# Residual add and fp8 quantisation steps reassigned among TensorE, VectorE, ScalarE and GpSimd in the attention phase

A Trainium2 kernel in raw Bass, reviewed for correctness before it was run.

## The reference

~~~python
import numpy as np
import jax
import jax.numpy as jnp
def _softmax(x, axis=-1):
    return jax.nn.softmax(x, axis=axis)
def _gelu(x):
    return jax.nn.gelu(x, approximate=True)
def _silu(x):
    return jax.nn.silu(x)
def _sigmoid(x):
    return jax.nn.sigmoid(x)
def _layernorm(x, axis=-1, eps=1e-05):
    m = jnp.mean(x, axis=axis, keepdims=True)
    v = jnp.var(x, axis=axis, keepdims=True)
    return (x - m) / jnp.sqrt(v + eps)
def _scatter_add(tgt, idx, src, axis=0):
    return tgt.at[idx].add(src)
def _segment_sum(src, seg, n):
    return jax.ops.segment_sum(src, seg, n)
kernel_name = 'mk_xattn_ffn_d1_seqx_r4_3042fd'
def setup_inputs(seed: int=0):
    np.random.seed(seed)
    _w = jnp.asarray
    def _rec_inputs():
        import jax
        import jax.numpy as jnp
        _rk = jax.random.key(seed)
        x = -7.109e-05 + 0.9999 * jax.random.normal(jax.random.fold_in(_rk, 1), (4, 512, 512), jnp.float32)
        _lenS = 512 - jax.random.randint(jax.random.fold_in(_rk, 7), (4,), 0, max(1, 512 // 4) + 1, jnp.int32)
        _lenS2 = 512 - jax.random.randint(jax.random.fold_in(_rk, 8), (4,), 0, max(1, 512 // 4) + 1, jnp.int32)
        _ctx_2048P = jax.random.normal(jax.random.fold_in(_rk, 11), (4, 16, 512), jnp.float32)
        _ctx_2048c = jax.random.dirichlet(jax.random.fold_in(_rk, 511), 0.3 * jnp.ones((16,), jnp.float32), (4, 512))
        _ctx_2048t = jnp.einsum('bsk,bkd->bsd', _ctx_2048c, _ctx_2048P)
        _ctx_2048t = _ctx_2048t * jax.lax.rsqrt(jnp.mean(jnp.square(_ctx_2048t)) + 1e-12) * 0.953939
        ctx_2048 = -3.05549e-07 + 0.0199987 * (_ctx_2048t + 0.3 * jax.random.normal(jax.random.fold_in(_rk, 611), (4, 512, 512), jnp.float32))
        return (x, ctx_2048)
    x, ctx_2048 = _rec_inputs()
    def _L0_xattn_setup():
        import jax, jax.numpy as jnp
        import numpy as np
        FP8_MAX = 448.0
        ACT_EPS = 0.0001
        W_EPS = 1e-06
        BLK = 128
        def quant_dequant_act_1x128(x):
            E, M, K = x.shape
            xb = x.reshape(E, M, K // BLK, BLK)
            amax = jnp.max(jnp.abs(xb), axis=-1, keepdims=True)
            safe = jnp.maximum(amax, ACT_EPS)
            q = (xb * (FP8_MAX / safe)).astype(jnp.float8_e4m3fn)
            return (q.astype(jnp.float32) * (safe / FP8_MAX)).reshape(E, M, K)
        def quant_dequant_weight_128x128(w):
            E, N, K = w.shape
            wb = w.reshape(E, N // BLK, BLK, K // BLK, BLK)
            amax = jnp.max(jnp.abs(wb), axis=(2, 4), keepdims=True)
            safe = jnp.maximum(amax, W_EPS)
            q = (wb * (FP8_MAX / safe)).astype(jnp.float8_e4m3fn)
            return (q.astype(jnp.float32) * (safe / FP8_MAX)).reshape(E, N, K)
        key = jax.random.key(seed)
        kx, kw = jax.random.split(key)
        E, M, K, N = (8, 1024, 512, 512)
        x = jax.random.normal(kx, (E, M, K), dtype=jnp.float32)
        weight = jax.random.normal(kw, (E, N, K), dtype=jnp.float32) * 0.02
        return {'x': x, 'weight': weight}
    _L0_xattn_all = _L0_xattn_setup()
    _L0_xattn_in = {k: v for k, v in _L0_xattn_all.items() if k in ()}
    del _L0_xattn_all
    def _L0_ffn_setup():
        import jax, jax.numpy as jnp
        import numpy as np
        B, T, D = (4, 512, 512)
        E = 8
        K = 2
        F = 2048 // (E // 2)
        key = jax.random.key(seed)
        ks = jax.random.split(key, 5)
        s_in = 1.0 / np.sqrt(D)
        s_mid = 1.0 / np.sqrt(F)
        x = jax.random.normal(ks[0], (B, T, D), dtype=jnp.float32)
        Wr = jax.random.normal(ks[1], (D, E), dtype=jnp.float32) * s_in
        Wg = jax.random.normal(ks[2], (E, D, F), dtype=jnp.float32) * s_in
        Wu = jax.random.normal(ks[3], (E, D, F), dtype=jnp.float32) * s_in
        Wd = jax.random.normal(ks[4], (E, F, D), dtype=jnp.float32) * s_mid
        return {'x': x, 'Wr': Wr, 'Wg': Wg, 'Wu': Wu, 'Wd': Wd}
    _L0_ffn_all = _L0_ffn_setup()
    _L0_ffn_in = {k: v for k, v in _L0_ffn_all.items() if k in ('Wr', 'Wg', 'Wu', 'Wd')}
    del _L0_ffn_all
    return {'x': x, 'ctx_2048': ctx_2048, 'L0_ffn_Wr': _L0_ffn_in['Wr'], 'L0_ffn_Wg': _L0_ffn_in['Wg'], 'L0_ffn_Wu': _L0_ffn_in['Wu'], 'L0_ffn_Wd': _L0_ffn_in['Wd']}
def reference(x, ctx_2048, L0_ffn_Wr, L0_ffn_Wg, L0_ffn_Wu, L0_ffn_Wd):
    import jax
    import jax.numpy as jnp
    def _L0_xattn_ref(x, weight):
        import jax, jax.numpy as jnp
        import numpy as np
        FP8_MAX = 448.0
        ACT_EPS = 0.0001
        W_EPS = 1e-06
        BLK = 128
        def quant_dequant_act_1x128(x):
            E, M, K = x.shape
            xb = x.reshape(E, M, K // BLK, BLK)
            amax = jnp.max(jnp.abs(xb), axis=-1, keepdims=True)
            safe = jnp.maximum(amax, ACT_EPS)
            q = (xb * (FP8_MAX / safe)).astype(jnp.float8_e4m3fn)
            return (q.astype(jnp.float32) * (safe / FP8_MAX)).reshape(E, M, K)
        def quant_dequant_weight_128x128(w):
            E, N, K = w.shape
            wb = w.reshape(E, N // BLK, BLK, K // BLK, BLK)
            amax = jnp.max(jnp.abs(wb), axis=(2, 4), keepdims=True)
            safe = jnp.maximum(amax, W_EPS)
            q = (wb * (FP8_MAX / safe)).astype(jnp.float8_e4m3fn)
            return (q.astype(jnp.float32) * (safe / FP8_MAX)).reshape(E, N, K)
        xq = quant_dequant_act_1x128(x)
        wq = quant_dequant_weight_128x128(weight)
        return jnp.einsum('emk,enk->emn', xq, wq)
    def _L0_ffn_ref(x, Wr, Wg, Wu, Wd):
        import jax, jax.numpy as jnp
        import numpy as np
        B, T, D = (4, 512, 512)
        E = 8
        K = 2
        F = 2048 // (E // 2)
        probs = jax.nn.softmax(x @ Wr, axis=-1)
        topk_w, topk_idx = jax.lax.top_k(probs, K)
        topk_w = topk_w / jnp.sum(topk_w, axis=-1, keepdims=True)
        output = jnp.zeros_like(x)
        for i in range(E):
            sel = topk_idx == i
            w_i = jnp.sum(topk_w * sel.astype(x.dtype), axis=-1, keepdims=True)
            h = jax.nn.silu(x @ Wg[i]) * (x @ Wu[i])
            e_out = h @ Wd[i]
            output = output + w_i * e_out
        return output
    x = x + _L0_xattn_ref(_layernorm(x, axis=-1), ctx_2048)
    x = x + _L0_ffn_ref(_layernorm(x, axis=-1), L0_ffn_Wr, L0_ffn_Wg, L0_ffn_Wu, L0_ffn_Wd)
    return x
_drawn_inputs = setup_inputs
def setup_inputs(seed=0):
    import zlib
    import numpy as np
    out = dict(_drawn_inputs(seed))
    spreads = {}
    factors = {}
    for name, (base, spread) in spreads.items():
        noise = np.random.default_rng([zlib.crc32(name.encode()), seed]).standard_normal(out[name].shape)
        drawn = base * np.exp(spread * noise) if base else spread * noise
        out[name] = jnp.asarray(drawn.astype(out[name].dtype))
    for name, factor in factors.items():
        out[name] = (out[name] * factor).astype(out[name].dtype)
    return out
~~~

## The kernel before

This version passed the check below.

Parts that the change does not touch are left out, as marked.

~~~python
from contextlib import ExitStack
import concourse.bass as bass
from concourse import mybir
F32 = mybir.dt.float32
F32R = mybir.dt.float32r
BF16 = mybir.dt.bfloat16
I32 = mybir.dt.int32
U32 = mybir.dt.uint32
ALU = mybir.AluOpType
ACT = mybir.ActivationFunctionType
AX_X = mybir.AxisListType.X
ds = bass.ds
P = 128
B, S, D = 4, 512, 512
E, F, TOPK = 8, 512, 2
KC = D // P
TB = S // P
NT = B * TB
HB = TB // 2
LN_EPS = 1e-5
FP8_MAX, ACT_EPS, W_EPS = 448.0, 1e-4, 1e-6
CAP = B * S + P
ZROW = E * CAP
NTILE = (TOPK * B * S + E * (P - 1)) // P
NFULL = TOPK * B * S // P
FLIGHT = 8
T_PAR, T_WREADY, T_ROW, T_PAD, T_FREE, T_LAST, T_LOW, T_TILES, T_END = 0, 40, 80, 120, 128, 136, 138, 139, 140
EXP_MASK = 0x7F800000
MIN_NORMAL = 2.0 ** -6
ROUND_AT = 1.5 * 2.0 ** 20
class Chain:
    def __init__(self, eng, sem, per, i, before=0):
        self.eng, self.sem, self.per, self.start, self.n = eng, sem, per, before + i * per, 0
    def add(self, ins):
        ins.then_inc(self.sem, 1)
        self.n += 1
    def sync(self):
        self.eng.wait_ge(self.sem, self.start + self.n)
    def sync_alone(self, wait_alone):
        wait_alone(self.eng, self.sem, self.start + self.n)
    def link(self, ins):
        self.add(ins)
# ... lines 43 to 45 left out
def xattn_moe(nc, x, ctx_in, Wr, Wg, Wu, Wd, out):
    with ExitStack() as ctx:
        def sb(name, shape, dt):
            return ctx.enter_context(nc.sbuf_tensor(name, shape, dt))
        def sem(name):
            return ctx.enter_context(nc.semaphore(name))
# ... lines 52 to 79 left out
        NB = TB * KC
# ... lines 81 to 123 left out
        ps = [ctx.enter_context(nc.psum_tensor(f"ps{i}", [P, 512], F32)) for i in range(8)]
# ... lines 125 to 130 left out
        grouped = nc.dram_tensor("grouped", [ZROW + P, D], F32, kind="Internal").ap()
        results = nc.dram_tensor("results", [NTILE * P, D], F32, kind="Internal").ap()
# ... lines 133 to 135 left out
        x_loaded, ctx_loaded, wr_loaded = sem("x_loaded"), sem("ctx_loaded"), sem("wr_loaded")
        masks_ready, consts_ready, pool_set = sem("masks_ready"), sem("consts_ready"), sem("pool_set")
        dve_const = sem("dve_const")
        ctx_maxed, ctx_max_all, ctx_scaled = sem("ctx_maxed"), sem("ctx_max_all"), sem("ctx_scaled")
        x_scaled, ctx_quant, x_quant = sem("x_scaled"), sem("ctx_quant"), sem("x_quant")
        ln1_var, ln1_sd, ln1_ready, ln1_done = sem("ln1_var"), sem("ln1_sd"), sem("ln1_ready"), sem("ln1_done")
        ctx_magnified, ctx_biased, ctx_rounded, ctx_ready = sem("ctx_magnified"), sem("ctx_biased"), sem("ctx_rounded"), sem("ctx_ready")
        x_biased, x_rounded, xq_ready = sem("x_biased"), sem("x_rounded"), sem("xq_ready")
        cT_formed, cT_high, cT_low = sem("cT_formed"), sem("cT_high"), sem("cT_low")
        xT_formed, xT_high, xT_low = sem("xT_formed"), sem("xT_high"), sem("xT_low")
        attn_done, x1_ready, x1_stats = sem("attn_done"), sem("x1_ready"), sem("x1_stats")
        ln2_var, ln2_sd, ln2_ready, y2_ready = sem("ln2_var"), sem("ln2_sd"), sem("ln2_ready"), sem("y2_ready")
        yT_formed, yT_ready, logits_done = sem("yT_formed"), sem("yT_ready"), sem("logits_done")
        chosen, ranks_done, slots_ready = sem("chosen"), sem("ranks_done"), sem("slots_ready")
        scattered = sem("scattered")
        w_loaded = [sem("w_loaded0"), sem("w_loaded1")]
        w_split, w_ready = sem("w_split"), sem("w_ready")
# ... lines 153 to 166 left out
        dve_r, dve_t, dve_m = sem("dve_r"), sem("dve_t"), sem("dve_m")
        def wait_alone(eng, sem_, value):
            eng.wait_ge(sem_, value)
            eng.sem_inc(waited, 1)
        def table_value(eng, column, low, high=NTILE):
            return eng.value_load(tab[0:1, column:column + 1], min_val=low, max_val=high)
        block = ctx.enter_context(nc.Block())
        @block.sync
        def _(sp):
# ... lines 176 to 178 left out
            def load_ctx(b):
                sp.dma_start(ctxq[:, :, :], ctx_in[b].rearrange("(t p) d -> p t d", p=P)).then_inc(ctx_loaded, 16)
            load_ctx(0)
            load_x(0)
# ... lines 183 to 226 left out
            with sp.Fori(0, NT) as i:
                sp.wait_ge(row_ready, i + 1)
                sp.dma_start(out_rows[ds(i * P, P), :],
                             x1[:, ds(i, 1), :].rearrange("p a d -> p (a d)")).then_inc(out_stored, 16)
            sp.wait_ge(out_stored, 16 * NT)
        @block.gpsimd
        def _(pool):
            nc.gpsimd.memset(ident[:, :], 0.0).then_inc(pool_set, 1)
            nc.gpsimd.memset(before[:, :], 1.0).then_inc(pool_set, 1)
            nc.gpsimd.memset(ones[:, :], 1.0).then_inc(pool_set, 1)
            nc.gpsimd.iota(iot[:, :], pattern=[[1, 64]], base=0, channel_multiplier=0).then_inc(pool_set, 1)
            nc.gpsimd.iota(alti[:, :], pattern=[[0, E // 2], [-2, 2]], base=1, channel_multiplier=0).then_inc(pool_set, 1)
            pool.wait_ge(pool_set, 5)
            nc.gpsimd.affine_select(out=ident[:, :], in_=ident[:, :], compare_op=ALU.not_equal, fill=1.0,
                                    base=0, pattern=[[-1, P]], channel_multiplier=1).then_inc(masks_ready, 1)
            nc.gpsimd.affine_select(out=before[:, :], in_=before[:, :], compare_op=ALU.is_gt, fill=0.0,
                                    base=0, pattern=[[1, P]], channel_multiplier=-1).then_inc(masks_ready, 1)
            def load_weights(e, m, stage):
                src = weights[m][ds(e, 1)].rearrange("a (k p) f -> p (a k) f", p=P)
                pool.dma_start(wraw[:, stage, :, :], src).then_inc(w_loaded[stage], 16)
            def split_weights(m, slot_, stage, nth, count_before, last):
                wait_alone(pool, w_loaded[stage], 16 * (nth + 1))
                high, low = wsplit[:, slot_, m, 0, :, :], wsplit[:, slot_, m, 1, :, :]
                nc.gpsimd.tensor_scalar(high, wraw[:, stage, :, :], 1.0, 1.0, ALU.mult, ALU.mult).then_inc(w_split, 1)
                pool.wait_ge(w_split, count_before + 1)
                nc.gpsimd.tensor_tensor(low, wraw[:, stage, :, :], high.bitcast(F32),
                                        ALU.subtract).then_inc(w_split if last is None else w_ready, 1)
                if last is None:
                    wait_alone(pool, w_split, count_before + 2)
                else:
                    wait_alone(pool, w_ready, last)
            def ctx_max(b):
                pool.wait_ge(ctx_maxed, b + 1)
                nc.gpsimd.partition_all_reduce(cmax[:, :], cmaxp[:, :], P,
                                               bass.bass_isa.ReduceOp.max).then_inc(ctx_max_all, 1)
            def round_off(b, j, buf, mag, biased, rounded):
                pool.wait_ge(biased, TB * b + j + 1)
                nc.gpsimd.tensor_tensor(buf[:, j, :], buf[:, j, :], mag[:, j % 2, :], ALU.subtract).then_inc(rounded, 1)
            def ctx_bias(b, j):
                pool.wait_ge(ctx_magnified, TB * (b - 1) + j + 1)
                nc.gpsimd.tensor_tensor(ctxq[:, j, :], ctxq[:, j, :], magc[:, j % 2, :], ALU.add).then_inc(ctx_biased, 1)
            def quantisation(b):
                ctx_max(b)
                for j in range(TB):
                    if b > 0:
                        ctx_bias(b, j)
                    round_off(b, j, ctxq, magc, ctx_biased, ctx_rounded)
                for j in range(TB):
                    round_off(b, j, xq, magx, x_biased, x_rounded)
            def scatter(b):
                pool.wait_ge(slots_ready, b + 1)
                for j in range(TB):
                    for c in range(2):
                        nc.gpsimd.indirect_dma_start(
                            grouped[:, :], bass.IndirectOffsetOnAxis(ap=slot_i[:, j, c:c + 1], axis=0),
                            y2[b % 2][:, j, :], None).then_inc(scattered, 16)
            load_weights(0, 0, 0)
            quantisation(0)
# ... lines 285 to 292 left out
            scatter(1)
            pool.wait_ge(results_cleared, 16 * (B - 1))
            split_weights(2, 0, 0, 2, 4, 1)
            load_weights(1, 0, 0)
            scatter(2)
            scatter(3)
            pool.wait_ge(attn_done, NT)
            split_weights(0, 1, 0, 3, 5, None)
            load_weights(1, 2, 0)
            pool.wait_ge(scattered, 32 * NT)
            load_weights(1, 1, 1)
            split_weights(1, 1, 1, 0, 7, None)
            load_weights(2, 0, 1)
            split_weights(2, 1, 0, 4, 9, 2)
            load_weights(2, 1, 0)
            pool.wait_ge(table_ready, 1)
            def expert(e, slot_, nth0, nth1, before_, first_stage, load_next):
                free = pool.value_load(tab[0:1, ds(T_FREE + e - 2, 1)], min_val=1, max_val=NTILE + 1)
                wait_alone(pool, tiles_done, free)
                a, z = first_stage, 1 - first_stage
                n = [nth0, nth1]
# ... lines 314 to 325 left out
            expert(E - 1, 1, 12, 9, 35, 0, False)
            def fetch(i, which, fetched):
                nc.gpsimd.indirect_dma_start(
                    fetch_buf[i // FLIGHT][:, i % FLIGHT, :], None, results[:, :],
                    bass.IndirectOffsetOnAxis(ap=yrow_i[:, i, which:which + 1], axis=0)).then_inc(fetched, 16)
            pool.wait_ge(mix_ready, 1)
            wait_alone(pool, yt_stored, table_value(pool, T_LOW, NFULL // 2) * 16)
            for i in range(NT):
                fetch(i, 0, fetched_low)
            wait_alone(pool, yt_stored, table_value(pool, T_TILES, NFULL) * 16)
            for i in range(NT):
                pool.wait_ge(low_mixed, i + 1)
                if i >= FLIGHT:
                    pool.wait_ge(row_ready, i - FLIGHT + 1)
                fetch(i, 1, fetched_high[i % FLIGHT])
        @block.scalar
        def _(act):
            def ln1_deviation(b):
                act.wait_ge(ln1_var, b + 1)
                nc.scalar.activation(sd[:, 0, :], mv[:, 0, :, 1], ACT.Sqrt, bias=eps[:, :]).then_inc(ln1_sd, 1)
            def normalise(which, x_tile, j, out_, done):
                nc.scalar.activation(out_[:, j, :], x1[:, x_tile, :], ACT.Identity, bias=nmr[:, which, j:j + 1],
                                     scale=rstd[:, which, j:j + 1]).then_inc(done, 1)
            def ln1(b):
                act.wait_ge(ln1_ready, b + 1)
                if b > 0:
                    act.wait_ge(xT_formed, TB * b)
                for j in range(TB):
                    normalise(0, TB * b + j, j, xq, ln1_done)
            def keep_x1(b, j):
                act.wait_ge(attn_done, TB * b + j + 1)
                nc.scalar.activation(x1[:, TB * b + j, :], ps_at[j % 2][:, :], ACT.Copy).then_inc(x1_ready, 1)
            def ln2(b, half):
                act.wait_ge(ln2_ready, 2 * b + half + 1)
                act.wait_ge(x1_ready, TB * b + HB * half + HB)
                if b >= 2 and half == 0:
                    act.wait_ge(scattered, 32 * TB * (b - 1))
                for j in range(HB * half, HB * half + HB):
                    normalise(1, TB * b + j, j, y2[b % 2], y2_ready)
            def ln2_deviation(b, half):
                act.wait_ge(ln2_var, 2 * b + half + 1)
                nc.scalar.activation(sd[:, 1, HB * half:HB * half + HB], mv[:, 1, HB * half:HB * half + HB, 1],
                                     ACT.Sqrt, bias=eps[:, :]).then_inc(ln2_sd, 1)
            def scale_blocks(b, j, buf, factors, before_, count_before_, after_):
                act.wait_ge(before_, count_before_)
                for k in range(KC):
                    v = buf[:, j, k * P:(k + 1) * P]
                    last = nc.scalar.activation(v, v, ACT.Copy, scale=factors[:, KC * j + k:KC * j + k + 1])
                last.then_inc(after_, 1)
            def quantise_ctx(b, j):
                scale_blocks(b, j, ctxq, cinv, ctx_scaled, b + 1, ctx_quant)
            def quantise_x(b, j):
                scale_blocks(b, j, xq, xinv, x_scaled, b + 1, x_quant)
            def dequantise_ctx(b, j):
                scale_blocks(b, j, ctxq, csc, ctx_rounded, TB * b + j + 1, ctx_ready)
            def dequantise_x(b, j):
                scale_blocks(b, j, xq, xsc, x_rounded, TB * b + j + 1, xq_ready)
            def high_ctx(b):
                for k in range(KC):
                    act.wait_ge(cT_formed, KC * b + k + 1)
                    nc.scalar.activation(cT[:, 0, k, :], ps_T[k][:, :], ACT.Copy).then_inc(cT_high, 1)
            def high_x(b, j):
                act.wait_ge(xT_formed, TB * b + j + 1)
                nc.scalar.activation(xT[:, j, 0, :, :], ps_T[j][:, :].rearrange("p (k c) -> p k c", c=P),
                                     ACT.Copy).then_inc(xT_high, 1)
            def transposed_y2(b, j):
                act.wait_ge(yT_formed, TB * b + j + 1)
                nc.scalar.activation(y2T[:, j % 2, :, :], turned_in(j)[:, :].rearrange("p (k c) -> p k c", c=P),
                                     ACT.Copy).then_inc(yT_ready, 1)
            act.wait_ge(consts_ready, 1)
            nc.scalar.activation(table_pull[:, :], eps[:, :], ACT.Sqrt)
            ln1_deviation(0)
            quantise_ctx(0, 0)
            ln1(0)
            quantise_ctx(0, 1)
            quantise_ctx(0, 2)
            quantise_ctx(0, 3)
            ln1_deviation(1)
            for j in range(TB):
                quantise_x(0, j)
            for j in range(TB):
                dequantise_ctx(0, j)
            dequantise_x(0, 0)
            dequantise_x(0, 1)
            high_ctx(0)
            dequantise_x(0, 2)
            high_x(0, 0)
            high_x(0, 1)
            dequantise_x(0, 3)
            high_x(0, 2)
            high_x(0, 3)
            for b in range(B):
                if b + 1 < B:
                    ln1(b + 1)
                if b + 2 < B:
                    ln1_deviation(b + 2)
                if b >= 1:
                    ln2(b - 1, 1)
                keep_x1(b, 0)
                if b + 1 < B:
                    quantise_ctx(b + 1, 0)
                    quantise_ctx(b + 1, 1)
                keep_x1(b, 1)
                for j in range(HB, TB):
                    if b >= 1:
                        transposed_y2(b - 1, j)
                    if b + 1 < B:
                        quantise_ctx(b + 1, j)
                        quantise_x(b + 1, j - HB)
                if b + 1 < B:
                    dequantise_ctx(b + 1, 0)
                    dequantise_ctx(b + 1, 1)
                    quantise_x(b + 1, 2)
                    quantise_x(b + 1, 3)
                    keep_x1(b, 2)
                    keep_x1(b, 3)
                    dequantise_ctx(b + 1, 2)
                    dequantise_ctx(b + 1, 3)
                    dequantise_x(b + 1, 0)
                    ln2_deviation(b, 0)
                    dequantise_x(b + 1, 1)
                    ln2(b, 0)
                    high_ctx(b + 1)
                    dequantise_x(b + 1, 2)
                    high_x(b + 1, 0)
                    high_x(b + 1, 1)
                    for j in range(HB):
                        transposed_y2(b, j)
                    ln2_deviation(b, 1)
                    dequantise_x(b + 1, 3)
                    high_x(b + 1, 2)
                    high_x(b + 1, 3)
            keep_x1(B - 1, 2)
            ln2_deviation(B - 1, 0)
            ln2(B - 1, 0)
            keep_x1(B - 1, 3)
            ln2_deviation(B - 1, 1)
            for j in range(HB):
                transposed_y2(B - 1, j)
            ln2(B - 1, 1)
            for j in range(HB, TB):
                transposed_y2(B - 1, j)
            act.wait_ge(exp_in, 1)
            nc.scalar.activation(expo2, expo, ACT.Exp).then_inc(exp_done, 1)
            def high_rows(t):
                act.wait_ge(rT_formed, t + 1)
                nc.scalar.activation(rT[:, 0, :, :], ps_rT[:, :].rearrange("p (k c) -> p k c", c=P),
                                     ACT.Copy).then_inc(rT_high, 1)
            def silu(t):
                act.wait_ge(up_done, 2 * t + 1)
                nc.scalar.activation(sg, ps_g[:, :], ACT.Silu).then_inc(silu_done, 1)
            def high_hid(t):
                act.wait_ge(hT_formed, t + 1)
                nc.scalar.activation(hT[:, 0, :, :], ps_hT[:, :].rearrange("p (k c) -> p k c", c=P),
                                     ACT.Copy).then_inc(hT_high, 1)
            def result(t, first=False):
                act.wait_ge(tiles_done, t + 2)
                if not first:
                    act.wait_ge(yt_stored, 16 * t)
                nc.scalar.activation(yt, ps_y[:, :], ACT.Copy).then_inc(yt_ready, 1)
            high_rows(0)
            silu(0)
# ... lines 488 to 493 left out
            def tile(t):
                act.wait_ge(hid_ready, t)
                silu(t)
                high_rows(t + 1)
# ... lines 498 to 507 left out
        def _(dve):
            V = nc.vector
# ... lines 510 to 524 left out
                return ap.unsqueeze(2).broadcast_to([P, TB, E])
            def experts(ap, n=TB):
                return ap.unsqueeze(1).broadcast_to([P, n, E])
            def block_max(out_, buf):
                return V.tensor_reduce(out_[:, :], buf[:, :, :].rearrange("p t (k c) -> p (t k) c", c=P), AX_X, ALU.max,
                                       apply_absolute_value=True)
            def ln_aggregate(c, which, lo, n, var_ready):
                for j in range(lo, lo + n):
                    last = V.bn_aggr(mv[:, which, j, :], stats[:, which, j, :])
                    if j < lo + n - 1:
                        c.add(last)
                last.then_inc(var_ready, 1)
            def ln_scale(c, which, lo, n, ready):
                r_ = rstd[:, which, lo:lo + n]
                c.link(V.reciprocal(r_, sd[:, which, lo:lo + n]))
                V.scalar_tensor_tensor(nmr[:, which, lo:lo + n], mv[:, which, lo:lo + n, 0], -1.0, r_,
                                       ALU.mult, ALU.mult).then_inc(ready, 1)
            def ln2_aggregate(c, b, half):
                dve.wait_ge(x1_stats, TB * b + HB * half + HB)
                ln_aggregate(c, 1, HB * half, HB, ln2_var)
            def ln1_scale(c, b):
                dve.wait_ge(ln1_sd, b + 1)
                ln_scale(c, 0, 0, TB, ln1_ready)
                c.close()
            def ln2_scale(c, b, half):
                dve.wait_ge(ln2_sd, 2 * b + half + 1)
                ln_scale(c, 1, HB * half, HB, ln2_ready)
            def scales(c, maxima, scale, inv, floor, ready):
                c.link(V.tensor_scalar(maxima[:, :], maxima[:, :], floor, None, ALU.max))
                c.add(V.tensor_scalar(scale[:, :], maxima[:, :], 1.0 / FP8_MAX, None, ALU.mult))
                c.link(V.reciprocal(inv[:, :], maxima[:, :]))
                V.tensor_scalar(inv[:, :], inv[:, :], FP8_MAX, None, ALU.mult).then_inc(ready, 1)
            def ln1_stats(c, b):
                dve.wait_ge(x_loaded, 16 * (b + 1))
                for j in range(TB):
                    c.add(V.bn_stats(stats[:, 0, j, :], x1[:, TB * b + j, :]))
                c.sync()
                ln_aggregate(c, 0, 0, TB, ln1_var)
            def ctx_maxima(b):
                dve.wait_ge(ctx_loaded, 16 * (b + 1))
                block_max(cmaxp, ctxq).then_inc(ctx_maxed, 1)
            def x_maxima(c, b):
                dve.wait_ge(ln1_done, TB * (b + 1))
                c.link(block_max(xmax, xq))
            def ctx_scales(c, b):
                dve.wait_ge(ctx_max_all, b + 1)
                scales(c, cmax, csc, cinv, W_EPS, ctx_scaled)
            def to_grid(c, b, j, buf, mag, quantised, rounded, biased):
                v, m = buf[:, j, :], mag[:, j % 2, :]
                dve.wait_ge(quantised, TB * b + j + 1)
                if TB * b + j >= 2:
                    dve.wait_ge(rounded, TB * b + j - 1)
                c.link(V.tensor_scalar(m.bitcast(U32), v.bitcast(U32), EXP_MASK, None, ALU.bitwise_and))
                c.link(V.tensor_scalar(m, m, MIN_NORMAL, ROUND_AT, ALU.max, ALU.mult))
                V.tensor_tensor(v, v, m, ALU.add).then_inc(biased, 1)
            def ctx_magnitude(c, b, j):
                dve.wait_ge(ctx_quant, TB * b + j + 1)
                dve.wait_ge(ctx_rounded, TB * b + j - 1)
                m = magc[:, j % 2, :]
                c.link(V.tensor_scalar(m.bitcast(U32), ctxq[:, j, :].bitcast(U32), EXP_MASK, None, ALU.bitwise_and))
                V.tensor_scalar(m, m, MIN_NORMAL, ROUND_AT, ALU.max, ALU.mult).then_inc(ctx_magnified, 1)
            def ctx_to_grid(c, b, j):
                to_grid(c, b, j, ctxq, magc, ctx_quant, ctx_rounded, ctx_biased)
            def x_to_grid(c, b, j):
                to_grid(c, b, j, xq, magx, x_quant, x_rounded, x_biased)
            NL1, NL2, NQ0, NQ = TB + 3 + 1, 2 + 2, 1 + 3 + 3 + 2 * 2 * TB, 1 + 3 + 3 + 3 * TB
            def low_ctx(b):
                for k in range(KC):
                    dve.wait_ge(cT_high, KC * b + k + 1)
                    V.tensor_tensor(cT[:, 1, k, :], ps_T[k][:, :], cT[:, 0, k, :].bitcast(F32),
                                    ALU.subtract).then_inc(cT_low, 1)
            def low_x(b, j):
                dve.wait_ge(xT_high, TB * b + j + 1)
                V.tensor_tensor(xT[:, j, 1, :, :], ps_T[j][:, :].rearrange("p (k c) -> p k c", c=P),
                                xT[:, j, 0, :, :].bitcast(F32), ALU.subtract).then_inc(xT_low, 1)
            def x1_statistics(b, j):
                dve.wait_ge(x1_ready, TB * b + j + 1)
                V.bn_stats(stats[:, 1, j, :], x1[:, TB * b + j, :]).then_inc(x1_stats, 1)
            NR = 27
            def choose(r, b):
                dve.wait_ge(logits_done, b + 1)
                r.add(V.tensor_copy(rl[:, :, :], choice_bank(b)[:, 0:TB * E].rearrange("p (t e) -> p t e", e=E)))
                r.add(V.tensor_copy(cum[:, 0, :], cum[:, TB, :]))
                r.sync()
                src = rl
                for n in range(2):
                    r.link(V.tensor_reduce(top[:, n, :], src[:, :, :], AX_X, ALU.max))
                    r.link(V.tensor_tensor(eq[:, :, :], src[:, :, :], tiles(top[:, n, :]), ALU.is_equal))
                    r.link(V.tensor_tensor(eq[:, :, :], eq[:, :, :], experts(rev[:, :]), ALU.mult))
# ... lines 614 to 619 left out
                for j in range(TB):
                    last = V.tensor_tensor(cum[:, j + 1, :], cum[:, j, :], selb[:, j, :], ALU.add)
                    if j < TB - 1:
                        r.link(last)
                last.then_inc(chosen, 1)
            def give_slots(r, b):
                for n in range(2):
# ... lines 627 to 640 left out
            def first_layernorm(b):
                c = Chain(dve, dve_l, NL1, b)
                ln1_stats(c, b)
                return c
            ctx_maxima(0)
            first = first_layernorm(0)
            c = Chain(dve, dve_q, NQ0, 0)
            ctx_scales(c, 0)
            ln1_scale(first, 0)
            ctx_to_grid(c, 0, 0)
            first = first_layernorm(1)
            ctx_to_grid(c, 0, 1)
            x_maxima(c, 0)
            scales(c, xmax, xsc, xinv, ACT_EPS, x_scaled)
            ctx_to_grid(c, 0, 2)
            ctx_to_grid(c, 0, 3)
            ln1_scale(first, 1)
# ... lines 658 to 664 left out
            for b in range(B):
                if b + 2 < B:
                    first = first_layernorm(b + 2)
                if b >= 1:
                    ln2_scale(second, b - 1, 1)
                    second.close()
                    r = Chain(dve, dve_r, NR, b - 1)
                low_x(b, 2)
                low_x(b, 3)
                second = Chain(dve, dve_a, NL2, b)
                if b + 1 < B:
                    c = Chain(dve, dve_q, NQ, b, NQ0)
                    ctx_maxima(b + 1)
                    x_maxima(c, b + 1)
                    ctx_scales(c, b + 1)
                    scales(c, xmax, xsc, xinv, ACT_EPS, x_scaled)
                    ctx_magnitude(c, b + 1, 0)
                    ctx_magnitude(c, b + 1, 1)
                if b + 2 < B:
                    ln1_scale(first, b + 2)
                if b >= 1 and b + 1 < B:
                    choose(r, b - 1)
                for j in range(HB):
                    if b + 1 < B:
                        ctx_magnitude(c, b + 1, HB + j)
                    x1_statistics(b, j)
                    if b + 1 < B:
                        x_to_grid(c, b + 1, j)
                ln2_aggregate(second, b, 0)
                for j in range(HB, TB):
                    x1_statistics(b, j)
                    if b + 1 < B:
                        x_to_grid(c, b + 1, j)
                    if j == HB:
                        ln2_scale(second, b, 0)
                ln2_aggregate(second, b, 1)
                if b >= 1 and b + 1 < B:
                    give_slots(r, b - 1)
                if b + 1 < B:
                    c.close()
                    low_ctx(b + 1)
                    low_x(b + 1, 0)
                    low_x(b + 1, 1)
            ln2_scale(second, B - 1, 1)
            second.close()
            choose(r, B - 2)
# ... lines 711 to 786 left out
            def gate(t):
                dve.wait_ge(up_done, 2 * t + 2)
                dve.wait_ge(silu_done, t + 1)
                V.tensor_tensor(hid, ps_u[:, :], sg, ALU.mult).then_inc(hid_ready, 1)
            def low_hid(t):
                dve.wait_ge(hT_high, t + 1)
# ... lines 793 to 805 left out
            with dve.Fori(NFULL, NTILE) as t:
                with dve.If(t < tiles_):
                    tile(t)
            def mix(buf, i, s, which, done):
                xi = x1[:, ds(i, 1), :].rearrange("p a d -> p (a d)")
                V.scalar_tensor_tensor(xi, buf[:, ds(s, 1), :].rearrange("p a d -> p (a d)"), wmix[:, which, ds(i, 1)],
                                       xi, ALU.mult, ALU.add).then_inc(done, 1)
            dve.wait_ge(mix_ready, 1)
            dve.wait_ge(fetched_low, 16 * NT)
# ... lines 815 to 823 left out
        def _(pe):
            def turn_ctx(b):
                for k in range(KC):
                    pe.wait_ge(ctx_ready, TB * (b + 1))
                    if b > 0:
                        pe.wait_ge(xT_low, TB * b)
                    for j in range(TB):
                        last = nc.tensor.transpose(ps_T[k][:, j * P:(j + 1) * P], ctxq[:, j, k * P:(k + 1) * P],
                                                   ident[:, :])
                    last.then_inc(cT_formed, 1)
            def turn_x(b, j):
                pe.wait_ge(xq_ready, TB * b + j + 1)
                pe.wait_ge(cT_low, KC * b + j + 1)
                for k in range(KC):
                    last = nc.tensor.transpose(ps_T[j][:, k * P:(k + 1) * P], xq[:, j, k * P:(k + 1) * P],
                                               ident[:, :])
                last.then_inc(xT_formed, 1)
            def attention(b, j):
                if TB * b + j >= 2:
                    pe.wait_ge(x1_ready, TB * b + j - 1)
                nc.tensor.matmul(ps_at[j % 2][:, :], ident[:, :], x1[:, TB * b + j, :], start=True, stop=False)
                pe.wait_ge(xT_low, TB * b + j + 1)
                n = 0
                for k in range(KC):
                    for xp, cp in ((0, 0), (0, 1), (1, 0)):
                        last = nc.tensor.matmul(ps_at[j % 2][:, :], xT[:, j, xp, k, :], cT[:, cp, k, :],
                                                start=False, stop=(n == 3 * KC - 1))
                        n += 1
                last.then_inc(attn_done, 1)
            def router(b, half):
                first, second_ = HB * half, HB * half + 1
                for j in (first, second_):
                    pe.wait_ge(y2_ready, TB * b + j + 1)
                    for k in range(KC):
                        last = nc.tensor.transpose(turned_in(j)[:, k * P:(k + 1) * P], y2[b % 2][:, j, k * P:(k + 1) * P],
                                                   ident[:, :])
                    last.then_inc(yT_formed, 1)
                for j in (first, second_):
                    pe.wait_ge(yT_ready, TB * b + j + 1)
# ... lines 863 to 865 left out
                if half == 1:
                    last.then_inc(logits_done, 1)
            def ranks(b):
                pe.wait_ge(chosen, b + 1)
                nc.tensor.matmul(choice_bank(b)[:, TB * E:2 * TB * E], before[:, :], selb[:, :, :].rearrange("p t e -> p (t e)"),
                                 start=True, stop=False)
                nc.tensor.matmul(choice_bank(b)[:, TB * E:2 * TB * E], ones[:, :], cum[:, 0:TB, :].rearrange("p t e -> p (t e)"),
                                 start=False, stop=True).then_inc(ranks_done, 1)
            pe.wait_ge(masks_ready, 2)
            pe.wait_ge(wr_loaded, 16)
# ... lines 876 to 878 left out
            for b in range(B):
                attention(b, 0)
                attention(b, 1)
                if b >= 1:
                    pe.wait_ge(xT_low, TB * (b + 1))
                    router(b - 1, 1)
                attention(b, 2)
# ... lines 886 to 888 left out
                if b + 1 < B:
# ... lines 890 to 892 left out
                    if b >= 1:
                        pe.wait_ge(slots_ready, b)
                pe.wait_ge(x1_ready, TB * b + 3)
                router(b, 0)
                if b + 1 < B:
# ... lines 898 to 901 left out
            pe.wait_ge(slots_ready, B - 1)
            nc.tensor.matmul(ps_small[:, 0:E], ones[:, :], cum[:, TB, :], start=True, stop=True).then_inc(counts_done, 1)
            ranks(B - 1)
            def turn_rows(t):
# ... lines 906 to 911 left out
            def gate_up(t):
# ... lines 913 to 916 left out
                for m, bank in ((0, ps_g), (1, ps_u)):
                    n = 0
                    for k in range(KC):
                        for xp, wp in ((0, 0), (0, 1), (1, 0)):
                            last = nc.tensor.matmul(bank[:, :], rT[:, xp, k, :], wsplit[:, ds(slot_, 1), m, wp, k, :],
                                                    start=(n == 0), stop=(n == 3 * KC - 1))
                            n += 1
                    last.then_inc(up_done, 1)
            def down(t, first=False):
                slot_ = expert_of(t)
                pe.wait_ge(hT_low, t + 1)
# ... lines 928 to 930 left out
                for k in range(KC):
                    for hp, wp in ((0, 0), (0, 1), (1, 0)):
                        last = nc.tensor.matmul(ps_y[:, :], hT[:, hp, k, :], wsplit[:, ds(slot_, 1), 2, wp, k, :],
                                                start=(n == 0), stop=(n == 3 * KC - 1))
                        n += 1
                last.then_inc(tiles_done, 1)
            def turn_hid(t):
                pe.wait_ge(hid_ready, t + 1)
                for k in range(KC):
                    last = nc.tensor.transpose(ps_hT[:, k * P:(k + 1) * P], hid[:, k * P:(k + 1) * P], ident[:, :])
                last.then_inc(hT_formed, 1)
            pe.wait_ge(table_ready, 1)
            turn_rows(0).then_inc(rT_formed, 1)
            nc.tensor.matmul(ps_small[:, 0:E], ones[:, :], cum[:, TB, :], start=True, stop=True).then_inc(tiles_done, 1)
            gate_up(0)
            turn_rows(1).then_inc(rT_formed, 1)
# ... lines 947 to 964 left out
_INS = ['x', 'ctx_2048', 'L0_ffn_Wr', 'L0_ffn_Wg', 'L0_ffn_Wu', 'L0_ffn_Wd']
_OUTS = [((4, 512, 512), 'float32')]
def kernel(**inputs):
# ... lines 968 to 973 left out
    for name in _INS:
        a = _np.ascontiguousarray(inputs[name])
        arrays[f"in_{name}_dram"] = a
        args.append(nc.dram_tensor(f"in_{name}_dram", a.shape, _mybir.dt.from_np(a.dtype), kind="ExternalInput").ap())
    for i, (shape, dtype) in enumerate(_OUTS):
        dt = _mybir.dt.from_np(_np.dtype(dtype))
        args.append(nc.dram_tensor(f"out_{i}_dram", shape, dt, kind="ExternalOutput").ap())
# ... lines 981 to 984 left out
~~~

## The change

The residual is no longer put through TensorE with an identity matmul. TensorE leaves only the attention product in PSUM, and VectorE adds it to `x1` in place and takes the layernorm statistics in the same step. For batches after the first, the scaling of `xq` by `xinv` moves from ScalarE to GpSimd, between the context rounding steps, and VectorE again does the whole `to_grid` sequence for the context. ScalarE's program loses the `keep_x1` PSUM copies and becomes a shorter sequence per batch, and one chain length `NQ` now serves every batch.

~~~diff
--- before.py
+++ after.py
@@ -28,10 +28,10 @@
 EXP_MASK = 0x7F800000
 MIN_NORMAL = 2.0 ** -6
 ROUND_AT = 1.5 * 2.0 ** 20
 class Chain:
-    def __init__(self, eng, sem, per, i, before=0):
-        self.eng, self.sem, self.per, self.start, self.n = eng, sem, per, before + i * per, 0
+    def __init__(self, eng, sem, per, i):
+        self.eng, self.sem, self.per, self.start, self.n = eng, sem, per, i * per, 0
     def add(self, ins):
         ins.then_inc(self.sem, 1)
         self.n += 1
     def sync(self):
@@ -138,13 +138,13 @@
         dve_const = sem("dve_const")
         ctx_maxed, ctx_max_all, ctx_scaled = sem("ctx_maxed"), sem("ctx_max_all"), sem("ctx_scaled")
         x_scaled, ctx_quant, x_quant = sem("x_scaled"), sem("ctx_quant"), sem("x_quant")
         ln1_var, ln1_sd, ln1_ready, ln1_done = sem("ln1_var"), sem("ln1_sd"), sem("ln1_ready"), sem("ln1_done")
-        ctx_magnified, ctx_biased, ctx_rounded, ctx_ready = sem("ctx_magnified"), sem("ctx_biased"), sem("ctx_rounded"), sem("ctx_ready")
+        ctx_biased, ctx_rounded, ctx_ready = sem("ctx_biased"), sem("ctx_rounded"), sem("ctx_ready")
         x_biased, x_rounded, xq_ready = sem("x_biased"), sem("x_rounded"), sem("xq_ready")
         cT_formed, cT_high, cT_low = sem("cT_formed"), sem("cT_high"), sem("cT_low")
         xT_formed, xT_high, xT_low = sem("xT_formed"), sem("xT_high"), sem("xT_low")
-        attn_done, x1_ready, x1_stats = sem("attn_done"), sem("x1_ready"), sem("x1_stats")
+        attn_done, x1_ready = sem("attn_done"), sem("x1_ready")
         ln2_var, ln2_sd, ln2_ready, y2_ready = sem("ln2_var"), sem("ln2_sd"), sem("ln2_ready"), sem("y2_ready")
         yT_formed, yT_ready, logits_done = sem("yT_formed"), sem("yT_ready"), sem("logits_done")
         chosen, ranks_done, slots_ready = sem("chosen"), sem("ranks_done"), sem("slots_ready")
         scattered = sem("scattered")
@@ -258,20 +258,23 @@
             def ctx_max(b):
                 pool.wait_ge(ctx_maxed, b + 1)
                 nc.gpsimd.partition_all_reduce(cmax[:, :], cmaxp[:, :], P,
                                                bass.bass_isa.ReduceOp.max).then_inc(ctx_max_all, 1)
+            def quantise_x(b, j):
+                pool.wait_ge(x_scaled, b + 1)
+                for k in range(KC):
+                    v = xq[:, j, k * P:(k + 1) * P]
+                    last = nc.gpsimd.tensor_scalar(v, v, xinv[:, KC * j + k:KC * j + k + 1], 1.0, ALU.mult, ALU.mult)
+                last.then_inc(x_quant, 1)
             def round_off(b, j, buf, mag, biased, rounded):
                 pool.wait_ge(biased, TB * b + j + 1)
                 nc.gpsimd.tensor_tensor(buf[:, j, :], buf[:, j, :], mag[:, j % 2, :], ALU.subtract).then_inc(rounded, 1)
-            def ctx_bias(b, j):
-                pool.wait_ge(ctx_magnified, TB * (b - 1) + j + 1)
-                nc.gpsimd.tensor_tensor(ctxq[:, j, :], ctxq[:, j, :], magc[:, j % 2, :], ALU.add).then_inc(ctx_biased, 1)
             def quantisation(b):
                 ctx_max(b)
                 for j in range(TB):
+                    round_off(b, j, ctxq, magc, ctx_biased, ctx_rounded)
                     if b > 0:
-                        ctx_bias(b, j)
-                    round_off(b, j, ctxq, magc, ctx_biased, ctx_rounded)
+                        quantise_x(b, j)
                 for j in range(TB):
                     round_off(b, j, xq, magx, x_biased, x_rounded)
             def scatter(b):
                 pool.wait_ge(slots_ready, b + 1)
@@ -351,14 +354,10 @@
                 if b > 0:
                     act.wait_ge(xT_formed, TB * b)
                 for j in range(TB):
                     normalise(0, TB * b + j, j, xq, ln1_done)
-            def keep_x1(b, j):
-                act.wait_ge(attn_done, TB * b + j + 1)
-                nc.scalar.activation(x1[:, TB * b + j, :], ps_at[j % 2][:, :], ACT.Copy).then_inc(x1_ready, 1)
             def ln2(b, half):
                 act.wait_ge(ln2_ready, 2 * b + half + 1)
-                act.wait_ge(x1_ready, TB * b + HB * half + HB)
                 if b >= 2 and half == 0:
                     act.wait_ge(scattered, 32 * TB * (b - 1))
                 for j in range(HB * half, HB * half + HB):
                     normalise(1, TB * b + j, j, y2[b % 2], y2_ready)
@@ -373,12 +372,11 @@
                     last = nc.scalar.activation(v, v, ACT.Copy, scale=factors[:, KC * j + k:KC * j + k + 1])
                 last.then_inc(after_, 1)
             def quantise_ctx(b, j):
                 scale_blocks(b, j, ctxq, cinv, ctx_scaled, b + 1, ctx_quant)
-            def quantise_x(b, j):
-                scale_blocks(b, j, xq, xinv, x_scaled, b + 1, x_quant)
-            def dequantise_ctx(b, j):
-                scale_blocks(b, j, ctxq, csc, ctx_rounded, TB * b + j + 1, ctx_ready)
+            def dequantise_ctx(b):
+                for j in range(TB):
+                    scale_blocks(b, j, ctxq, csc, ctx_rounded, TB * b + j + 1, ctx_ready)
             def dequantise_x(b, j):
                 scale_blocks(b, j, xq, xsc, x_rounded, TB * b + j + 1, xq_ready)
             def high_ctx(b):
                 for k in range(KC):
@@ -401,11 +399,10 @@
             quantise_ctx(0, 2)
             quantise_ctx(0, 3)
             ln1_deviation(1)
             for j in range(TB):
-                quantise_x(0, j)
-            for j in range(TB):
-                dequantise_ctx(0, j)
+                scale_blocks(0, j, xq, xinv, x_scaled, 1, x_quant)
+            dequantise_ctx(0)
             dequantise_x(0, 0)
             dequantise_x(0, 1)
             high_ctx(0)
             dequantise_x(0, 2)
@@ -416,32 +413,19 @@
             high_x(0, 3)
             for b in range(B):
                 if b + 1 < B:
                     ln1(b + 1)
-                if b + 2 < B:
-                    ln1_deviation(b + 2)
                 if b >= 1:
                     ln2(b - 1, 1)
-                keep_x1(b, 0)
-                if b + 1 < B:
-                    quantise_ctx(b + 1, 0)
-                    quantise_ctx(b + 1, 1)
-                keep_x1(b, 1)
-                for j in range(HB, TB):
-                    if b >= 1:
+                for j in range(TB):
+                    if b >= 1 and j >= HB:
                         transposed_y2(b - 1, j)
                     if b + 1 < B:
                         quantise_ctx(b + 1, j)
-                        quantise_x(b + 1, j - HB)
+                if b + 2 < B:
+                    ln1_deviation(b + 2)
                 if b + 1 < B:
-                    dequantise_ctx(b + 1, 0)
-                    dequantise_ctx(b + 1, 1)
-                    quantise_x(b + 1, 2)
-                    quantise_x(b + 1, 3)
-                    keep_x1(b, 2)
-                    keep_x1(b, 3)
-                    dequantise_ctx(b + 1, 2)
-                    dequantise_ctx(b + 1, 3)
+                    dequantise_ctx(b + 1)
                     dequantise_x(b + 1, 0)
                     ln2_deviation(b, 0)
                     dequantise_x(b + 1, 1)
                     ln2(b, 0)
@@ -454,12 +438,10 @@
                     ln2_deviation(b, 1)
                     dequantise_x(b + 1, 3)
                     high_x(b + 1, 2)
                     high_x(b + 1, 3)
-            keep_x1(B - 1, 2)
             ln2_deviation(B - 1, 0)
             ln2(B - 1, 0)
-            keep_x1(B - 1, 3)
             ln2_deviation(B - 1, 1)
             for j in range(HB):
                 transposed_y2(B - 1, j)
             ln2(B - 1, 1)
@@ -527,9 +509,12 @@
                 return ap.unsqueeze(1).broadcast_to([P, n, E])
             def block_max(out_, buf):
                 return V.tensor_reduce(out_[:, :], buf[:, :, :].rearrange("p t (k c) -> p (t k) c", c=P), AX_X, ALU.max,
                                        apply_absolute_value=True)
+            def ln_stats(c, which, b, j):
+                c.add(V.bn_stats(stats[:, which, j, :], x1[:, TB * b + j, :]))
             def ln_aggregate(c, which, lo, n, var_ready):
+                c.sync()
                 for j in range(lo, lo + n):
                     last = V.bn_aggr(mv[:, which, j, :], stats[:, which, j, :])
                     if j < lo + n - 1:
                         c.add(last)
@@ -538,11 +523,8 @@
                 r_ = rstd[:, which, lo:lo + n]
                 c.link(V.reciprocal(r_, sd[:, which, lo:lo + n]))
                 V.scalar_tensor_tensor(nmr[:, which, lo:lo + n], mv[:, which, lo:lo + n, 0], -1.0, r_,
                                        ALU.mult, ALU.mult).then_inc(ready, 1)
-            def ln2_aggregate(c, b, half):
-                dve.wait_ge(x1_stats, TB * b + HB * half + HB)
-                ln_aggregate(c, 1, HB * half, HB, ln2_var)
             def ln1_scale(c, b):
                 dve.wait_ge(ln1_sd, b + 1)
                 ln_scale(c, 0, 0, TB, ln1_ready)
                 c.close()
@@ -556,10 +538,9 @@
                 V.tensor_scalar(inv[:, :], inv[:, :], FP8_MAX, None, ALU.mult).then_inc(ready, 1)
             def ln1_stats(c, b):
                 dve.wait_ge(x_loaded, 16 * (b + 1))
                 for j in range(TB):
-                    c.add(V.bn_stats(stats[:, 0, j, :], x1[:, TB * b + j, :]))
-                c.sync()
+                    ln_stats(c, 0, b, j)
                 ln_aggregate(c, 0, 0, TB, ln1_var)
             def ctx_maxima(b):
                 dve.wait_ge(ctx_loaded, 16 * (b + 1))
                 block_max(cmaxp, ctxq).then_inc(ctx_maxed, 1)
@@ -576,19 +557,13 @@
                     dve.wait_ge(rounded, TB * b + j - 1)
                 c.link(V.tensor_scalar(m.bitcast(U32), v.bitcast(U32), EXP_MASK, None, ALU.bitwise_and))
                 c.link(V.tensor_scalar(m, m, MIN_NORMAL, ROUND_AT, ALU.max, ALU.mult))
                 V.tensor_tensor(v, v, m, ALU.add).then_inc(biased, 1)
-            def ctx_magnitude(c, b, j):
-                dve.wait_ge(ctx_quant, TB * b + j + 1)
-                dve.wait_ge(ctx_rounded, TB * b + j - 1)
-                m = magc[:, j % 2, :]
-                c.link(V.tensor_scalar(m.bitcast(U32), ctxq[:, j, :].bitcast(U32), EXP_MASK, None, ALU.bitwise_and))
-                V.tensor_scalar(m, m, MIN_NORMAL, ROUND_AT, ALU.max, ALU.mult).then_inc(ctx_magnified, 1)
             def ctx_to_grid(c, b, j):
                 to_grid(c, b, j, ctxq, magc, ctx_quant, ctx_rounded, ctx_biased)
             def x_to_grid(c, b, j):
                 to_grid(c, b, j, xq, magx, x_quant, x_rounded, x_biased)
-            NL1, NL2, NQ0, NQ = TB + 3 + 1, 2 + 2, 1 + 3 + 3 + 2 * 2 * TB, 1 + 3 + 3 + 3 * TB
+            NL1, NL2, NQ = TB + 3 + 1, TB + 2 + 2, 1 + 3 + 3 + 2 * 2 * TB
             def low_ctx(b):
                 for k in range(KC):
                     dve.wait_ge(cT_high, KC * b + k + 1)
                     V.tensor_tensor(cT[:, 1, k, :], ps_T[k][:, :], cT[:, 0, k, :].bitcast(F32),
@@ -596,11 +571,14 @@
             def low_x(b, j):
                 dve.wait_ge(xT_high, TB * b + j + 1)
                 V.tensor_tensor(xT[:, j, 1, :, :], ps_T[j][:, :].rearrange("p (k c) -> p k c", c=P),
                                 xT[:, j, 0, :, :].bitcast(F32), ALU.subtract).then_inc(xT_low, 1)
-            def x1_statistics(b, j):
+            def add_attention(a, b, j):
+                dve.wait_ge(attn_done, TB * b + j + 1)
+                V.tensor_tensor(x1[:, TB * b + j, :], ps_at[j % 2][:, :], x1[:, TB * b + j, :],
+                                ALU.add).then_inc(x1_ready, 1)
                 dve.wait_ge(x1_ready, TB * b + j + 1)
-                V.bn_stats(stats[:, 1, j, :], x1[:, TB * b + j, :]).then_inc(x1_stats, 1)
+                ln_stats(a, 1, b, j)
             NR = 27
             def choose(r, b):
                 dve.wait_ge(logits_done, b + 1)
                 r.add(V.tensor_copy(rl[:, :, :], choice_bank(b)[:, 0:TB * E].rearrange("p (t e) -> p t e", e=E)))
@@ -643,9 +621,9 @@
                 ln1_stats(c, b)
                 return c
             ctx_maxima(0)
             first = first_layernorm(0)
-            c = Chain(dve, dve_q, NQ0, 0)
+            c = Chain(dve, dve_q, NQ, 0)
             ctx_scales(c, 0)
             ln1_scale(first, 0)
             ctx_to_grid(c, 0, 0)
             first = first_layernorm(1)
@@ -672,33 +650,31 @@
                 low_x(b, 2)
                 low_x(b, 3)
                 second = Chain(dve, dve_a, NL2, b)
                 if b + 1 < B:
-                    c = Chain(dve, dve_q, NQ, b, NQ0)
+                    c = Chain(dve, dve_q, NQ, b + 1)
                     ctx_maxima(b + 1)
                     x_maxima(c, b + 1)
                     ctx_scales(c, b + 1)
                     scales(c, xmax, xsc, xinv, ACT_EPS, x_scaled)
-                    ctx_magnitude(c, b + 1, 0)
-                    ctx_magnitude(c, b + 1, 1)
+                    for j in range(TB):
+                        ctx_to_grid(c, b + 1, j)
                 if b + 2 < B:
                     ln1_scale(first, b + 2)
                 if b >= 1 and b + 1 < B:
                     choose(r, b - 1)
                 for j in range(HB):
-                    if b + 1 < B:
-                        ctx_magnitude(c, b + 1, HB + j)
-                    x1_statistics(b, j)
+                    add_attention(second, b, j)
                     if b + 1 < B:
                         x_to_grid(c, b + 1, j)
-                ln2_aggregate(second, b, 0)
+                ln_aggregate(second, 1, 0, HB, ln2_var)
                 for j in range(HB, TB):
-                    x1_statistics(b, j)
+                    add_attention(second, b, j)
                     if b + 1 < B:
                         x_to_grid(c, b + 1, j)
                     if j == HB:
                         ln2_scale(second, b, 0)
-                ln2_aggregate(second, b, 1)
+                ln_aggregate(second, 1, HB, HB, ln2_var)
                 if b >= 1 and b + 1 < B:
                     give_slots(r, b - 1)
                 if b + 1 < B:
                     c.close()
@@ -838,17 +814,16 @@
                     last = nc.tensor.transpose(ps_T[j][:, k * P:(k + 1) * P], xq[:, j, k * P:(k + 1) * P],
                                                ident[:, :])
                 last.then_inc(xT_formed, 1)
             def attention(b, j):
+                pe.wait_ge(xT_low, TB * b + j + 1)
                 if TB * b + j >= 2:
                     pe.wait_ge(x1_ready, TB * b + j - 1)
-                nc.tensor.matmul(ps_at[j % 2][:, :], ident[:, :], x1[:, TB * b + j, :], start=True, stop=False)
-                pe.wait_ge(xT_low, TB * b + j + 1)
                 n = 0
                 for k in range(KC):
                     for xp, cp in ((0, 0), (0, 1), (1, 0)):
                         last = nc.tensor.matmul(ps_at[j % 2][:, :], xT[:, j, xp, k, :], cT[:, cp, k, :],
-                                                start=False, stop=(n == 3 * KC - 1))
+                                                start=(n == 0), stop=(n == 3 * KC - 1))
                         n += 1
                 last.then_inc(attn_done, 1)
             def router(b, half):
                 first, second_ = HB * half, HB * half + 1
~~~

## The check

The check is the build for the chip, then a run in the instruction-level simulator with its race detector on. The run must end, and the outputs must be finite and agree with the reference within bounds. The ways it can end:

A. it passes
B. a data race: two accesses to the same memory (SBUF, PSUM or DRAM) that nothing orders, a PSUM bank conflict among them
C. a semaphore race: a wait that different increments can meet, or an increment or clear that is not ordered with a wait and can change what the wait sees
D. deadlock or hang: instructions wait on each other for ever, whether the build finds the cycle, the simulator stops, or the run times out
E. NaN or inf turns up in an output or on the way
F. wrong values: finite, but they differ from the reference by more than the check allows
G. a read of memory that was never written or still holds another tile's data, or an access out of bounds
H. the build refuses the kernel: no space, an operand or instruction that the hardware rules do not allow, or a check of the builder such as low-precision accumulation
I. the chip stops the program with an error

## The review, before the run

**Chain counts.** The waits are `start + n`, so each chain must use exactly `per` increments.
- `NL2 = TB + 2 + 2 = 8`. The increments are four `bn_stats`, one `bn_aggr` per half and one `reciprocal` per half, which is 8.
- In that chain, `c.sync()` waits for 2 before the first aggregate and for 6 before the second. Both values have been issued by then.
- `NQ = 23`. That is one for `x_maxima`, three for each `scales`, and two links in each of eight `to_grid` calls.
- Batch 0 used 23 before as well, so `Chain(dve, dve_q, NQ, b + 1)` starts at 23(b+1), where the last chain ended.
- `NL1 = 8` is unchanged, since the sync only moved into `ln_aggregate`.

**`ps_at` banks.** PE writes tile i once `x1_ready` reaches i-1, which means tile i-2 has been consumed. `x1_ready` now comes from the VectorE add that reads the bank, so the guard still covers the reader. The first matmul has `start=(n == 0)`, so dropping the identity matmul leaves no stale accumulation. The add has one PSUM and one SBUF input, within the limit in the Trainium skill's "PSUM — Partial Sum Buffer".

**`x1`.**
- ScalarE's ln1 reads precede the in-place write through `ln1_done`, on which `x_maxima` waits.
- `bn_stats` waits on `x1_ready` for its own tile.
- `ln2` lost its `x1_ready` wait, but `ln2_ready` is raised by VectorE after that wait, so the order follows.
- `router(b, 0)` keeps `pe.wait_ge(x1_ready, TB * b + 3)`. `ln2_scale(second, b, 0)` follows the add for j = 2, so `y2_ready` implies it too.

**`xq`, `xinv`, `xsc`.**
- GpSimd waits on `x_scaled`, raised after VectorE saw `ln1_done` and finished the maxima.
- `xinv` is rewritten only after `x_to_grid` has seen all four `x_quant` increments.
- ScalarE no longer waits on `x_scaled` after batch 0. Its read of `xsc` follows `x_rounded`, which follows `x_biased`, which follows the write of `xsc`.

**`x_quant` has two incrementers.** ScalarE gives 1 to 4 and GpSimd gives the rest. VectorE waits for 4 in `x_to_grid(c, 0, 3)` before it raises `x_scaled` to 2, and GpSimd needs that 2. The two sets cannot mix. `ctx_biased` had the same split in the passing version.

**Only the last GpSimd block increments.** The four `tensor_scalar` calls work on disjoint columns. Each core runs its share in order and an instruction completes only when all cores are done (Trainium skill, "GPSIMD Engine Reference"). The fourth completion therefore covers the first three. ScalarE's `scale_blocks` uses the same form.

**Deadlock, trip b = 1.**
- VectorE passes `low_x(1, 2..3)`, the maxima and the scales, then `ctx_to_grid(c, 2, j)`.
- For j = 2 it needs ScalarE past `transposed_y2(0, 2)`, so PE must run `router(0, 1)`. That needs `xT_low` at 8 and `y2_ready`, both already on their way.
- GpSimd alternates `round_off` with `quantise_x`, and `x_scaled` is already up.
- `ln1_deviation(3)` follows `quantise_ctx(2, 3)`, and VectorE asks for it only after `ctx_to_grid(c, 2, 3)`.
- `ln2_deviation(1, 0)` needs `x_rounded` for tile 0 and `ln2_var`. Both precede VectorE's wait on `ln2_sd`.
- In trip 2, `ln2(2, 0)` waits for `scatter(0)`. GpSimd can finish `quantisation(3)` without that ln2.
- In the last trip ScalarE has no quantisation, and `ln2_deviation(3, 0)` follows directly.

No cycle appears.

**Shared small buffers.** `rstd` and `nmr` for ln1 are rewritten after `ln1_sd`, which ScalarE raises after `ln1(b + 1)`. `magc` and `magx` keep the `rounded` guard.

**Numerics.** The residual add is plain fp32. The multiply by `xinv` and then 1.0 gives the same product as before.

**Least trust:** GpSimd's `quantise_x`, with its split semaphore and single increment. The elided GpSimd order and bank assignments come next, but they are unchanged and passed before.

A 0.86, B 0.04, C 0.03, D 0.03, E 0.00, F 0.02, G 0.01, H 0.01, I 0.00
Forecast: A

## The result

The version passed the check.

## Why

The version passed with the race detector on. The riskiest places hold for the following reasons.

**Residual add on VectorE.** `add_attention` waits for `attn_done`, reads `ps_at[j % 2]`, writes `x1` and raises `x1_ready`. For tile i, PE's reuse guard `pe.wait_ge(x1_ready, TB * b + j - 1)` waits for i-1 increments. Tiles 0 to i-2 have then been read, and i-2 is the last attention tile to use that bank. A wait one lower would let a matmul overwrite an unread bank.

The dropped identity matmul carried `start=True`. That flag moved to the first attention matmul through `start=(n == 0)`. Had `start=False` stayed, the product would have been added to old bank contents wherever the written-bits were set.

**The wait removed from `ln2`.** ScalarE still waits for `ln2_ready`. VectorE raises it after the chain from `x1_ready` through `bn_stats`, `c.sync()`, `ln2_var` and `ln2_sd`. The `c.sync()` in `ln_aggregate` now stands in for the old wait on `x1_stats`.

**Chain lengths.** `NL2` grew from 4 to 8 because `bn_stats` now increments the chain's semaphore. `NQ` went back to 23 for every batch because the context's `to_grid` has two links per tile again. Unless `close`, whose body is left out, refuses a wrong count, a stale 4 would have made successive chains overlap in their values, so a wait in a later batch could be met by an earlier one's increments.

**`x_quant` from two engines.** ScalarE raises it four times for batch 0 and GpSimd for the rest. GpSimd's program runs `quantisation(0)` first, and its `round_off` calls on `xq` wait for `x_biased` up to 4. Each of those increments follows VectorE's wait for that tile's `x_quant`. The two sets of increments therefore cannot mix.

**GpSimd writing `xq`.** The wait on `x_scaled` puts the write after `x_maxima` has read `xq`. The later `round_off` on the same tile waits for `x_biased`, which follows `x_quant`. GpSimd thus never reads its own scaled block without a semaphore in between.

**No cycle over the context loop.** In trip b, while b + 1 < B, VectorE runs all four `ctx_to_grid(c, b + 1, j)` before `add_attention(second, b, 0)`. For b ≥ 1, tiles 2 and 3 need ScalarE past `transposed_y2(b - 1, j)`, which needs PE's `router(b - 1, 1)`. PE runs that after `attention(b, 1)` and before `attention(b, 2)`. Tiles 4b and 4b+1 need `x1_ready` at 4b-1 and 4b, values that earlier trips supply. With the router after `attention(b, 2)`, PE would need 4b+1, which VectorE could not yet give, and all three engines would stop. That ordering was not run.

**The evidence leaves some things open.** ScalarE's removed `keep_x1` calls also held its later writes of `cT` behind `attn_done`. `ln2(b, 0)`, through `ln2_ready`, still holds them behind tiles 0 to 2 of the trip. For tile 3 what remains is `cT_formed` and PE's program order, and part of that order is in lines left out. The pass shows no race was reported there. The bank assignments and the prologue's `x_to_grid` calls are left out too. No timing is shown.

## On a chip

`quantise_x` on GpSimd raises one semaphore on the last of four instructions, so all four writes are covered only if each Q7 core finishes its share in order and an instruction completes only when all eight cores are done; the Trainium skill's "GPSIMD Engine Reference" supports this, though it also says that consecutive Pool instructions are not a barrier between cores. Whether the simulator lets the eight cores drift apart is not shown, and no chip run is shown.

## The review in hindsight

The forecast was right. The chain counts decided it, together with the trip-by-trip check that VectorE's longer context loop waits on nothing that needs `add_attention` of the same trip.

There are three gaps. The review checked the wait that `ln2` lost, but did not ask what else the removed `keep_x1` calls ordered. Their `act.wait_ge(attn_done, TB * b + j + 1)` for the last tile stood before `high_ctx(b + 1)` in ScalarE's program, and so held ScalarE's write of `cT` behind `attention(b, 3)`. After the change, in ScalarE's program the wait on `cT_formed` is what holds that write behind tile 3, through PE's program order, and that deserved a line.

The review also closed the shared `x_quant` with "VectorE waits for 4 in `x_to_grid(c, 0, 3)`", a call in lines left out. GpSimd's own `round_off` waits on `x_biased` in `quantisation(0)`, which are printed, would have closed it.

The deadlock paragraph says that PE must run `router(0, 1)`, but does not state the point that makes it safe: the router sits between `attention(b, 1)` and `attention(b, 2)`.

## What to carry to other kernels

When work moves from one engine to another, list every wait that leaves the old engine's program and ask what later accesses on that engine it also ordered. Recount each chain's increments per trip against its declared length. Where a semaphore gets a second incrementing engine, find the wait that ends the first engine's share before the second's begins. When an engine gains a loop ahead of a step that others wait for, trace what each wait in that loop needs from those others.
